# A change to a kernel

A Trainium2 kernel in raw Bass. Each change is traced through the code before it is run; then its result is given, and at the end why.

## The inputs

From the reference program:

~~~python
kernel_name = 'mk_xattn_ffn_d4_seqx_r8_8037a9'
~~~

The reference program's inputs, by name, type and shape:

~~~text
x: float32 [32, 56, 128]
ctx_768: float32 [32, 1500, 96]
mask_BxS2_bf1: bool [32, 1500]
L0_xattn_Wq: float32 [128, 128]
L0_xattn_bq: float32 [128]
L0_xattn_Wkv: float32 [256, 96]
L0_xattn_bkv: float32 [256]
L0_xattn_Wo: float32 [128, 128]
L0_xattn_bo: float32 [128]
L0_ffn_gate_w: float32 [9, 128]
L0_ffn_dyn_gate_w: float32 [8, 64, 128]
L0_ffn_dyn_up_w: float32 [8, 64, 128]
L0_ffn_dyn_down_w: float32 [8, 128, 64]
L0_ffn_sh_gate_w: float32 [1, 256, 128]
L0_ffn_sh_up_w: float32 [1, 256, 128]
L0_ffn_sh_down_w: float32 [1, 128, 256]
L1_xattn_Wq: float32 [128, 1024]
L1_xattn_Wk: float32 [96, 1024]
L1_xattn_Wv: float32 [96, 1024]
L1_xattn_Wo: float32 [1024, 128]
L1_xattn_bo: float32 [128]
L1_ffn_router_w: float32 [4, 128, 4]
L1_ffn_router_b: float32 [4, 4]
L1_ffn_ln_g: float32 [4, 4, 128]
L1_ffn_ln_b: float32 [4, 4, 128]
L1_ffn_w1: float32 [4, 4, 128, 512]
L1_ffn_b1: float32 [4, 4, 512]
L1_ffn_w2: float32 [4, 4, 512, 128]
L1_ffn_b2: float32 [4, 4, 128]
L2_xattn_Wq: float32 [128, 128]
L2_xattn_Wk: float32 [96, 128]
L2_xattn_Wv: float32 [96, 128]
L2_xattn_Wo: float32 [128, 128]
L2_ffn_Wg: float32 [8, 128]
L2_ffn_W1: float32 [8, 256, 128]
L2_ffn_W2: float32 [8, 256, 128]
L2_ffn_W3: float32 [8, 128, 256]
L3_xattn_Wq: float32 [128, 128]
L3_xattn_bq: float32 [128]
L3_xattn_Wk: float32 [96, 128]
L3_xattn_bk: float32 [128]
L3_xattn_Wv: float32 [96, 128]
L3_xattn_bv: float32 [128]
L3_ffn_weight: float32 [128, 128]
L3_ffn_bias: float32 [128]
~~~

## The kernel

This version passes the check below. Parts that the changes do not touch are left out, as marked.

~~~python
from contextlib import ExitStack
import concourse.bass as bass
from concourse import mybir
F32 = mybir.dt.float32
F32R = mybir.dt.float32r
U8 = mybir.dt.uint8
U32 = mybir.dt.uint32
ALU = mybir.AluOpType
ACT = mybir.ActivationFunctionType
AX = mybir.AxisListType
P = 128
D = 128
B, L = 32, 56
S, C = 1500, 96
# ... lines 15 to 17 left out
BANKS, BK = 3, 500
GT = KT // BANKS
CR = C + 2
CO = C + 1
PAIR = 2 * L
NP = B // 2
# ... lines 24 to 27 left out
HEADS = 16
# ... lines 29 to 46 left out
def chain(eng, sem):
    count = [0]
    def link(ins):
        count[0] += 1
        ins.then_inc(sem, 1)
        eng.wait_ge(sem, count[0])
# ... lines 53 to 98 left out
def context_prep(nc, g, ctx_d, mask_d, ctx_t):
    with ExitStack() as ctx:
# ... lines 101 to 112 left out
        def _(sp):
# ... lines 114 to 118 left out
            with sp.Fori(1, NP) as i:
# ... lines 120 to 126 left out
        def _(pe):
            def pair(i, first):
                for h in range(2):
                    pe.wait_ge(loaded[h], 16 * (i + 1))
                    for k in range(BANKS):
                        if not first:
# ... lines 133 to 138 left out
            with pe.Fori(1, NP) as i:
                pair(i, False)
        @block.vector
        def _(dve):
# ... lines 143 to 149 left out
            def pair(i, first):
                for h in range(2):
                    for k in range(BANKS):
                        dve.wait_ge(turned, 6 * i + 3 * h + k + 1)
                        if not first and k == 0:
# ... lines 155 to 157 left out
            with dve.Fori(1, NP) as i:
                pair(i, False)
        @block.scalar
        def _(act):
            act.wait_ge(ones, 1)
            with act.Fori(0, NP) as i:
# ... lines 164 to 169 left out
def renorm(nc, g, name, base, addt=None, scale=None, raw_t=None, norm=True):
    with ExitStack() as ctx:
# ... lines 172 to 203 left out
        def _(dve):
            link = chain(dve, dved)
            for n, a, b in groups:
# ... lines 207 to 213 left out
                if norm:
                    link(dve.tensor_reduce(mu[:, a:b], v, AX.X, ALU.add))
                    link(dve.tensor_scalar(mu[:, a:b], mu[:, a:b], 1.0 / D, None, ALU.mult))
                    link(dve.tensor_tensor(xc[:, a:b, :], v, bc(mu, a, b), ALU.subtract))
# ... lines 218 to 229 left out
        def _(act):
            for n, a, b in groups if raw_t is not None else ():
                act.wait_ge(raw_turned, n + 1)
                act.activation(raw_t[:, a * P:b * P].rearrange("p (t c) -> p t c", c=P), psb[n][:, 0:b - a, :],
                               ACT.Copy).then_inc(raw_kept, 1)
            for n, a, b in groups if norm else ():
                act.wait_ge(back, n + 1)
                act.activation(g.xnt[:, a * P:b * P].rearrange("p (t c) -> p t c", c=P), psb[n][:, 0:b - a, :],
                               ACT.Copy).then_inc(kept, 1)
def attention(nc, g, name, ctx_d, ctx_t, heads, kc, scale, loads, turns, masked, q_bias, o_bias, mask_row, vo_direct):
    hc = heads // kc
    with ExitStack() as outer:
# ... lines 242 to 290 left out
                    if rhs is None:
                        src = lhs()
                        k = src.shape[0]
                        m = pe.transpose(ps[n % 8][0:rows, 0:cols], src, g.ident[0:k, 0:k])
                    else:
                        m = pe.matmul(ps[n % 8][0:rows, 0:cols], lhs(), rhs(), start=True, stop=True)
                    m.then_inc(made, 1)
            @block.vector
            def _(dve):
                for n, (t, v) in enumerate(clears):
                    dve.memset(t, v).then_inc(cleared, 1)
                    dve.wait_ge(cleared, n + 1)
                if heads == HEADS:
                    hm = g.hm8 if kc == 1 else g.hm64
                for n, (_, _, rows, cols, dst, sc) in enumerate(jobs):
                    if n == nturn:
                        dve.wait_ge(kept, nturn) if nturn else None
                        dve.wait_ge(loaded, 16 * len(moves))
                        for q, (dst_w, src_w, w) in enumerate(((wkm, "wkT", CR), (wvm, "wvT", CO))):
                            if q == 1 and vo_direct:
                                continue
                            s4 = tile[src_w][:, :, :].rearrange("p k (o c) -> p k o c", o=1)
                            d4 = dst_w[:, :, :].rearrange("p (k h) c -> p k h c", k=kc)
                            if heads == 1:
                                ins = dve.tensor_copy(d4, s4)
                            else:
                                m4 = hm[:, 0:hc].rearrange("p (k h c) -> p k h c", k=1, c=1)
                                ins = dve.tensor_tensor(d4, s4.broadcast_to([P, kc, hc, w]),
                                                        m4.broadcast_to([P, kc, hc, w]), ALU.mult)
                            ins.then_inc(mixed, 1)
                    dve.wait_ge(made, n + 1)
                    out, src = dst(), ps[n % 8][0:rows, 0:cols]
                    if len(out.shape) == 3:
                        src = src.rearrange("p (a b) -> p a b", a=out.shape[1])
                    dve.tensor_scalar(out, src, sc, None, ALU.mult).then_inc(kept, 1)
        full = heads == HEADS
        gp = 1 if full else 2
        ng = NP // gp
        slots = 2 * gp
        nu = 2 * HEADS * L // P if full else gp
        total = nu * ng
        tg = gp * PAIR
        hq = min(heads, TC // PAIR)
        nq = heads // hq
        width = heads * L if full else P // 2
        with ExitStack() as ctx:
            st = Stage(nc, ctx, name + "m")
            raw = st.sb("raw", [CR, slots, S])
            cxt = st.sb("cxt", [CR, slots, 2, S], F32R)
            cn = st.sb("cn", [NK, slots, KT, CO])
            q32 = st.sb("q32", [CR, TC])
            qhi, qlo = (st.sb(n, [CR, slots, width if full else P], F32R) for n in ("qhi", "qlo"))
            prob = st.sb("prob", [P, 2, S])
            prob_t = st.sb("prob_t", [NK, 2, KT, P])
            bank_max, neg_max = st.sb("bank_max", [P, 2, BANKS]), st.sb("neg_max", [P, 2])
            den, on = st.sb("den", [P, 2]), st.sb("on", [P, 2, CO])
            on_t = st.sb("on_t", [CO, slots, width])
            ps_s = st.ps("ps_s", [P, BANKS, 512])
            ps_t = [st.ps(f"ps_t{n}", [P, 512]) for n in range(2)]
            ps_o, ps_r, ps_q = st.ps("ps_o", [P, 512]), st.ps("ps_r", [P, 512]), st.ps("ps_q", [P, 512])
            ctx_in = [st.sem(f"ctx_in{h}") for h in range(slots)]
            ctxt_in = [st.sem(f"ctxt_in{h}") for h in range(slots)]
            high_made = [st.sem(f"high_made{h}") for h in range(slots)]
            low_made = [st.sem(f"low_made{h}") for h in range(slots)]
            (ones_set, scored, bank_maxed, maxed, exped, turned, kept_dve, kept_act, summed, denned, normed,
             o_turned, o_kept, q_made, q_added, q_kept, projected, out_kept) = (st.sem(x) for x in (
                 "ones_set", "scored", "bank_maxed", "maxed", "exped", "turned", "kept_dve", "kept_act", "summed",
                 "denned", "normed", "o_turned", "o_kept", "q_made", "q_added", "q_kept", "projected", "out_kept"))
            ctx_v = ctx_d.rearrange("b (p t) c -> p b t c", t=KT)
            block = ctx.enter_context(nc.Block())
            def sequences(u):
                u %= nu
                return [u * slots // nu] if full else [2 * u, 2 * u + 1]
            def first_of(u):
                return not full or u % nu % (nu // 2) == 0
            def used(h):
                return (h + 1) * nu // 2 if full else h // 2 + 1
            peel = -(-4 // nu)
            behind = 1 + 3 // nu
            def steps(eng, step):
# ... lines 371 to 385 stand in the diff
                def load(i, first):
                    for h in range(slots):
                        if not first:
                            sp.wait_ge(low_made[h], i)
                        sp.dma_start(raw[:, h, :], ctx_t[bass.ds(slots * i + h, 1), :, :].rearrange("o r s -> (o r) s")
                                     ).then_inc(ctxt_in[h], 16)
                    for h in range(slots):
                        if not first:
                            sp.wait_ge(summed, nu * i - nu + used(h))
                        sp.dma_start(cn[:, h, :, 0:C],
                                     ctx_v[:, bass.ds(slots * i + h, 1), :, :].rearrange("p o t c -> p (o t) c")
                                     ).then_inc(ctx_in[h], 16)
                load(0, True)
                with sp.Fori(1, ng) as i:
                    load(i, False)
                for h in range(slots):
                    sp.wait_ge(ctx_in[h], 16 * ng)
                    sp.wait_ge(ctxt_in[h], 16 * ng)
            @block.gpsimd
# ... lines 405 to 417 stand in the diff
            @block.tensor
            def _(pe):
                def queries(i, q):
                    n = nq * i + q
                    if not isinstance(n, int) or n > 0:
                        pe.wait_ge(q_kept, n)
                    if q == 0 and (not isinstance(i, int) or i > behind):
                        pe.wait_ge(out_kept, i - behind)
                    for h in range(hq):
                        m = pe.matmul(ps_q[0:CR, h * tg:(h + 1) * tg], a_w[:, q * hq + h, :],
                                      g.xnt[:, bass.ds(i * tg, tg)], start=True, stop=True)
                    m.then_inc(q_made, 1)
                def scores(i, u):
                    v = nu * i + u
                    for h in sequences(u) if first_of(u) else ():
                        pe.wait_ge(low_made[h], i + 1)
                    if u == 0:
                        pe.wait_ge(q_kept, nq * (i + 1))
                    for k in range(BANKS):
                        if later(i, u, 0):
                            pe.wait_ge(exped, BANKS * (v - 1) + k + 1)
                        keys = slice(k * BK, (k + 1) * BK)
                        for h in sequences(u):
                            at = (slice(u * P - h * width, (u + 1) * P - h * width)) if full else slice(0, P)
                            for part, w in ((qhi, 0), (qhi, 1), (qlo, 0)):
                                m = pe.matmul(ps_s[:, k, 0:BK], part[:, h, at], cxt[:, h, w, keys],
                                              start=(part is qhi and w == 0 and h == sequences(u)[0]),
                                              stop=(part is qlo and h == sequences(u)[-1]))
                        m.then_inc(scored, 1)
                def turn(i, u, k):
                    v = nu * i + u
                    pe.wait_ge(exped, BANKS * v + k + 1)
                    if k < 2:
                        if later(i, u, 0):
                            pe.wait_ge(*((kept_dve, 2 * v) if k == 0 else (kept_act, v)))
                    else:
                        pe.wait_ge(kept_dve, 2 * v + 1)
                    for q in range(GT):
                        t = k * GT + q
                        m = pe.transpose(ps_t[(BANKS * u + k) % 2][0:NK, q * P:(q + 1) * P],
                                         prob[:, u % 2, t * NK:(t + 1) * NK], g.ident[:])
                    m.then_inc(turned, 1)
                def sums(i, u):
                    v = nu * i + u
                    pe.wait_ge(kept_dve, 2 * v + 2)
                    pe.wait_ge(kept_act, v + 1)
                    for h in sequences(u) if first_of(u) else ():
                        pe.wait_ge(ctx_in[h], 16 * (i + 1 + (u // nu)))
                    if later(i, u, 0):
                        pe.wait_ge(normed, v)
                    hs = sequences(u)
                    part = P // len(hs)
                    for n, h in enumerate(hs):
                        at = slice(n * part, (n + 1) * part)
                        for t in range(KT):
                            m = pe.matmul(ps_o[at, 0:CO], prob_t[:, u % 2, t, at], cn[:, h, t, :],
                                          start=(t == 0), stop=(t == KT - 1))
                    m.then_inc(summed, 1)
                def o_turn(i, u):
                    v = nu * i + u
                    pe.wait_ge(normed, v + 1)
                    if later(i, u, 0):
                        pe.wait_ge(o_kept, v)
                    pe.transpose(ps_r[0:CO, 0:P], on[:, u % 2, :], g.ident[:]).then_inc(o_turned, 1)
                def project(i):
                    pe.wait_ge(o_kept, nu * (i + 1))
                    n = nq * (i + behind + 1)
                    pe.wait_ge(q_kept, min(n, nq * (ng + 1)) if isinstance(i, int) else n)
                    for h in range(heads):
                        m = pe.matmul(ps_q[:, 0:tg], vo[:, h, :], on_t[:, :, h * L:(h + 1) * L],
                                      start=(h == 0), stop=(h == heads - 1))
                    m.then_inc(projected, 1)
                def step(i, u):
                    if live(i, u, 0):
                        scores(i, u)
                    if live(i, u, 1):
                        turn(i, u - 1, 0)
                        turn(i, u - 1, 1)
                    if (u - 4) % nu == nu - 1 and live(i, u, 4):
                        project(i + (u - 4) // nu)
                    if live(i, u, 3):
                        o_turn(i, u - 3)
                    if live(i, u, 0) and u == nu - 1:
                        for q in range(nq):
                            queries(i + 1, q)
                    if live(i, u, 2):
                        sums(i, u - 2)
                    if live(i, u, 1):
                        turn(i, u - 1, 2)
                for q in range(nq):
                    queries(0, q)
                steps(pe, step)
            @block.vector
            def _(dve):
                def queries(i):
                    for q in range(nq):
                        n = nq * i + q
                        src = ps_q[0:CR, 0:hq * tg].rearrange("p (h b l) -> p b h l", h=hq, b=slots)
                        mid = q32[:, 0:hq * tg].rearrange("p (b h l) -> p b h l", b=slots, h=hq)
                        bias = cb[:, q * hq:(q + 1) * hq].rearrange("p (b h l) -> p b h l", b=1, l=1)
                        dve.wait_ge(q_made, n + 1)
                        dve.tensor_tensor(mid, src, bias.broadcast_to([CR, slots, hq, L]), ALU.add
                                          ).then_inc(q_added, 1)
                        if full:
                            cols = slice(q * hq * L, (q + 1) * hq * L)
                            views = [(qhi[:, :, cols], qlo[:, :, cols], q32[:, 0:hq * tg].rearrange(
                                "p (b c) -> p b c", b=slots))]
                        else:
                            views = [tuple(x[:, h::2, P // 2 * h:P // 2 * h + L] for x in (qhi, qlo)) +
                                     (q32[:, 0:tg].rearrange("p (b c) -> p b c", b=slots)[:, h::2, :],)
                                     for h in range(2)]
                        dve.wait_ge(q_added, (1 + len(views)) * n + 1)
                        for hi, _, x in views:
                            dve.tensor_copy(hi, x).then_inc(q_added, 1)
                        dve.wait_ge(q_added, (1 + len(views)) * (n + 1))
                        for m, (hi, lo, x) in enumerate(views):
                            ins = dve.tensor_tensor(lo, x, hi.bitcast(F32), ALU.subtract)
                        ins.then_inc(q_kept, 1)
                def maxima(i, u):
                    s = u % 2
                    v = nu * i + u
                    for k in range(BANKS):
                        dve.wait_ge(scored, BANKS * v + k + 1)
                        dve.tensor_reduce(bank_max[:, s, k:k + 1], ps_s[:, k, 0:BK], AX.X, ALU.max
                                          ).then_inc(bank_maxed, 1)
                    dve.wait_ge(bank_maxed, BANKS * (v + 1))
                    dve.tensor_reduce(neg_max[:, s:s + 1], bank_max[:, s, :], AX.X, ALU.max, negate=True
                                      ).then_inc(maxed, 1)
                def keep(i, u, k):
                    v = nu * i + u
                    dve.wait_ge(turned, BANKS * v + k + 1)
                    if later(i, u, 1):
                        dve.wait_ge(summed, v - 1)
                    dve.tensor_copy(prob_t[:, u % 2, k * GT:(k + 1) * GT, :],
                                    ps_t[(BANKS * u + k) % 2][0:NK, :].rearrange("p (t r) -> p t r", t=GT)
                                    ).then_inc(kept_dve, 1)
                def normalise(i, u):
                    s = u % 2
                    v = nu * i + u
                    dve.wait_ge(summed, v + 1)
                    dve.reciprocal(den[:, s:s + 1], ps_o[:, C:CO]).then_inc(denned, 1)
                    dve.wait_ge(denned, v + 1)
                    if later(i, u, 1):
                        dve.wait_ge(o_turned, v - 1)
                    dve.tensor_scalar(on[:, s, :], ps_o[:, 0:CO], den[:, s:s + 1], None, ALU.mult
                                      ).then_inc(normed, 1)
                def step(i, u):
                    if live(i, u, 0):
                        maxima(i, u)
                    if live(i, u, 1):
                        keep(i, u - 1, 0)
# ... lines 569 to 574 stand in the diff
                dve.memset(qlo[:].bitcast(F32), 0.0).then_inc(ones_set, 1)
# ... lines 576 to 584 stand in the diff
                    act.wait_ge(maxed, v + 1)
                    if later(i, u, 1):
                        act.wait_ge(turned, BANKS * (v - 1))
                    for k in range(BANKS):
                        act.activation(prob[:, s, k * BK:(k + 1) * BK], ps_s[:, k, 0:BK], ACT.Exp,
                                       bias=neg_max[:, s:s + 1]).then_inc(exped, 1)
                def keep(i, u):
                    v = nu * i + u
                    act.wait_ge(turned, BANKS * (v + 1))
                    if later(i, u, 1):
                        act.wait_ge(summed, v - 1)
                    act.activation(prob_t[:, u % 2, 2 * GT:KT, :],
                                   ps_t[(BANKS * u + 2) % 2][0:NK, :].rearrange("p (t r) -> p t r", t=GT),
                                   ACT.Copy).then_inc(kept_act, 1)
                def o_keep(i, u):
                    v = nu * i + u
                    act.wait_ge(o_turned, v + 1)
                    if u % nu == 0 and (not isinstance(i, int) or v > 0):
                        act.wait_ge(projected, i + u // nu)
                    flat = on_t[:].rearrange("p b c -> p (b c)")
                    act.activation(flat[:, u % nu * P:(u % nu + 1) * P], ps_r[0:CO, 0:P], ACT.Copy
                                   ).then_inc(o_kept, 1)
                def out(i):
                    act.wait_ge(projected, i + 1)
                    act.activation(g.addt[:, bass.ds(i * tg, tg)], ps_q[:, 0:tg], ACT.Identity,
                                   bias=ob[:, 0:1]).then_inc(out_kept, 1)
                def step(i, u):
                    if live(i, u, 0):
                        exps(i, u)
                    if (u - 4) % nu == nu - 1 and live(i, u, 4):
                        out(i + (u - 4) // nu)
                    if live(i, u, 3):
# ... lines 617 to 622 stand in the diff
        return x.rearrange("(h k d) c -> k h d c", h=HEADS, k=2)[part]
    return x.rearrange("(h k d) -> k h d", h=HEADS, k=2)[part]
def col(x):
    return x.rearrange("(p o) -> p o", o=1)
def spread(x, n):
    return x.rearrange("p (t o) -> p t o", o=1).broadcast_to([P, NT, n])
def logits(nc, g, name, xt, experts, w_dram, b_dram, w_turned, out):
    with ExitStack() as ctx:
        st = Stage(nc, ctx, name)
        raw, w, bias = st.sb("raw", [16, D]), st.sb("w", [D, experts]), st.sb("bias", [1, experts])
        psw, psl = st.ps("psw", [P, 512]), st.ps("psl", [P, NT, experts])
        loaded, turned, kept, made, done = (st.sem(x) for x in ("loaded", "turned", "kept", "made", "done"))
        n_in = 1 + (b_dram is not None)
        block = ctx.enter_context(nc.Block())
        @block.sync
        def _(sp):
            if b_dram is not None:
                sp.dma_start(bias[:], b_dram.rearrange("(o e) -> o e", o=1)).then_inc(loaded, 16)
            sp.dma_start(w[:] if w_turned else raw[0:experts, :], w_dram).then_inc(loaded, 16)
            sp.wait_ge(loaded, 16 * n_in)
        @block.tensor
        def _(pe):
            pe.wait_ge(loaded, 16 * n_in)
            if not w_turned:
                pe.transpose(psw[:, 0:experts], raw[0:experts, :], g.ident[0:experts, 0:experts]).then_inc(turned, 1)
                pe.wait_ge(kept, 1)
            for t in range(NT):
                if b_dram is not None:
                    pe.matmul(psl[:, t, :], g.ones[0:1, :], bias[:], start=True, stop=False)
                m = pe.matmul(psl[:, t, :], xt[:, t * P:(t + 1) * P], w[:], start=b_dram is None, stop=True)
            m.then_inc(made, 1)
        @block.vector
        def _(dve):
            if not w_turned:
                dve.wait_ge(turned, 1)
                dve.tensor_copy(w[:], psw[:, 0:experts]).then_inc(kept, 1)
            dve.wait_ge(made, 1)
            dve.tensor_copy(out, psl[:, :, :]).then_inc(done, 1)
def turn_weights(nc, g, name, experts, src, dst):
    with ExitStack() as ctx:
        st = Stage(nc, ctx, name)
        ps = [st.ps(f"ps{n}", [P, 512]) for n in range(4)]
        made, kept = st.sem("made"), st.sem("kept")
        block = ctx.enter_context(nc.Block())
        @block.tensor
        def _(pe):
            for n in range(4):
                for t in range(4 * n, min(4 * n + 4, NT)):
                    m = pe.transpose(ps[n][0:experts, (t % 4) * P:(t % 4 + 1) * P], src[:, t, :], g.ident[:])
                m.then_inc(made, 1)
        @block.vector
        def _(dve):
            for n in range(4):
                a, b = 512 * n, min(512 * n + 512, T)
                dve.wait_ge(made, n + 1)
                dve.tensor_copy(dst[0:experts, a:b], ps[n][0:experts, 0:b - a]).then_inc(kept, 1)
def route_mixer(nc, g, full, gw):
    with ExitStack() as ctx:
        st = Stage(nc, ctx, "mixer")
        t8 = lambda n: st.sb(n, [P, NT, 8])
        t1 = lambda n: st.sb(n, [P, NT])
        dyn, top, ptop, idx = t8("dyn"), t8("top"), t8("ptop"), st.sb("idx", [P, NT, 8], U32)
        idxf, mag, hot, alive, e1, e2, e3, rw, mask = (t8(n) for n in (
            "idxf", "mag", "hot", "alive", "e1", "e2", "e3", "rw", "mask"))
        s1, s2, csum, valid = t1("s1"), t1("s2"), t1("csum"), t1("valid")
        w9, carry = st.sb("w9", [P, NT, 9]), st.sb("carry", [P, NT, 8])
        ps = st.ps("ps", [P, 512])
        pst = st.ps("pst", [P, 512])
        dved, asked, exped, masked, counted = (st.sem(x) for x in ("dved", "asked", "exped", "masked", "counted"))
        block = ctx.enter_context(nc.Block())
        exps = []
        @block.vector
        def _(dve):
            link = chain(dve, dved)
            def exp(tile):
                exps.append(tile)
                dve.wait_ge(exped, len(exps))
            def tt(out, a, b, op):
                link(dve.tensor_tensor(out, a, b, op))
            def ask(ins):
                ins.then_inc(asked, 1)
            link(dve.tensor_copy(dyn[:], full[:, :, 0:8]))
# ... lines 705 to 717 left out
            ask(dve.tensor_tensor(ptop[:], top[:], top[:, :, 0:1].broadcast_to([P, NT, 8]), ALU.subtract))
# ... lines 719 to 725 left out
            for k in range(4):
# ... lines 727 to 732 left out
                link(dve.tensor_tensor(e1[:], thr, dyn[:], ALU.subtract))
# ... lines 734 to 749 left out
                link(dve.tensor_tensor(alive[:], alive[:], hot[:], ALU.subtract))
# ... lines 751 to 764 left out
            link(dve.tensor_copy(w9[:, :, 8:9], full[:, :, 8:9]))
            link(dve.tensor_reduce(s1[:], w9[:], AX.X, ALU.max))
            ask(dve.tensor_tensor(w9[:], w9[:], spread(s1[:], 9), ALU.subtract))
# ... lines 768 to 786 left out
def route_top2(nc, g, name, lg, experts, of_probs, w, wsum):
    with ExitStack() as ctx:
# ... lines 789 to 796 left out
        def _(dve):
            link = chain(dve, dved)
            if of_probs:
                link(dve.memset(v[:], -1.0))
                link(dve.tensor_reduce(s1[:], lg, AX.X, ALU.max))
                dve.tensor_tensor(v[:, :, 0:experts], lg, spread(s1[:], experts), ALU.subtract).then_inc(asked, 1)
# ... lines 803 to 816 left out
            if not of_probs:
                dve.tensor_tensor(v[:, :, 0:2], top[:, :, 0:2], top[:, :, 0:1].broadcast_to([P, NT, 2]),
                                  ALU.subtract).then_inc(asked, 1)
# ... lines 820 to 835 left out
def gated_mlp(nc, g, name, packs, up_srcs, down_srcs, pick, experts, gwt):
    with ExitStack() as outer:
        so = Stage(nc, outer, name)
        wg, wu, wd = (so.sb(n, [P, packs, D]) for n in ("wg", "wu", "wd"))
        with ExitStack() as ctx:
            st = Stage(nc, ctx, name + "w")
            raw = [st.sb(f"raw{n}", [P, packs, D]) for n in range(2)] + [st.sb("raw2", [P, packs * P])]
            ps = [st.ps(f"ps{n}", [P, 512]) for n in range(8)]
            loaded, made, kept = st.sem("loaded"), st.sem("made"), st.sem("kept")
            jobs = [(raw[w][:, k, :], (wg, wu)[w][:, k, :]) for w in range(2) for k in range(packs)]
            jobs += [(raw[2][:, k * P:(k + 1) * P], wd[:, k, :]) for k in range(packs)]
# ... lines 847 to 849 left out
            def _(sp):
                for w, k, n, src in up_srcs:
                    sp.dma_start(raw[w][:, k:k + n, :], src.rearrange("(k p) d -> p k d", p=P)).then_inc(loaded, 16)
                for k, n, src in down_srcs:
                    sp.dma_start(raw[2][:, k * P:(k + n) * P].rearrange("d (e i) -> d e i", e=src.shape[0]),
# ... lines 855 to 868 left out
        with ExitStack() as ctx:
# ... lines 870 to 877 left out
            def _(pe):
# ... lines 879 to 883 left out
                def chunk(c, first):
                    x = g.xnt[:, bass.ds(c * TC, TC)]
                    for k in range(packs):
                        n = packs * c + k
                        if not first or k >= 2:
                            pe.wait_ge(silued, n - 1)
                        pe.matmul(ps_g[k % 2][:, 0:TC], wg[:, k, :], x, start=True, stop=True).then_inc(gated, 1)
                        if not first or k >= 2:
# ... lines 892 to 895 left out
                        if k == 1 and not first:
# ... lines 897 to 901 left out
                with pe.Fori(1, NC) as c:
                    chunk(c, False)
            @block.scalar
            def _(act):
                def chunk(c, first):
                    for k in range(packs):
                        n = packs * c + k
                        act.wait_ge(gated, n + 1)
                        if not first or k >= 2:
# ... lines 911 to 913 left out
                    act.activation(g.addt[:, bass.ds(c * TC, TC)], ps_y[:, 0:TC], ACT.Copy).then_inc(kept, 1)
                chunk(0, True)
                with act.Fori(1, NC) as c:
                    chunk(c, False)
            @block.vector
            def _(dve):
                def chunk(c, first):
                    for k in range(packs):
# ... lines 922 to 927 left out
                        if not first or k >= 2:
# ... lines 929 to 932 left out
                with dve.Fori(1, NC) as c:
                    chunk(c, False)
ME, MF = 4, 4
def moe_layer(nc, g, name, w1_d, w2_d, b1_d, b2_d, lg_d, lb_d, gwt):
    with ExitStack() as ctx:
# ... lines 938 to 957 left out
        def _(pe):
            pe.wait_ge(loaded, 96)
            def chunk(c, first):
                def down(e, k):
                    n = 16 * c + 4 * e + k
                    pe.wait_ge(gelued, n + 1)
                    if k == 0 and not (first and e < 2):
# ... lines 965 to 967 left out
                for e in range(ME):
                    m = 4 * c + e
                    if not (first and e < 2):
                        pe.wait_ge(wkept, m - 1)
                    pe.wait_ge(scaled, m + 1)
                    for k in range(MF):
                        n = 16 * c + 4 * e + k
                        if not (first and e == 0 and k < 2):
# ... lines 976 to 985 left out
            with pe.Fori(1, NC) as c:
                chunk(c, False)
        @block.scalar
        def _(act):
            act.wait_ge(loaded, 96)
            def chunk(c, first):
                for e in range(ME):
                    for k in range(MF):
                        n = 16 * c + 4 * e + k
                        act.wait_ge(upped, n + 1)
                        if not (first and e == 0 and k < 2):
# ... lines 997 to 1000 left out
            with act.Fori(1, NC) as c:
                chunk(c, False)
        @block.vector
        def _(dve):
            dve.wait_ge(loaded, 96)
            def scale(c, e, first):
                m = 4 * c + e
                if not (first and e < 2):
# ... lines 1009 to 1011 left out
            def chunk(c, first):
                scale(c, 0, first)
                for e in range(ME):
                    m = 4 * c + e
                    if e + 1 < ME:
                        scale(c, e + 1, first)
# ... lines 1018 to 1031 left out
            with dve.Fori(1, NC) as c:
                chunk(c, False)
def mx_linear(nc, g, w_d, b_d):
    with ExitStack() as ctx:
# ... lines 1036 to 1051 left out
        def _(dve):
            link = chain(dve, dved)
            def quantise(x, n):
# ... lines 1055 to 1070 left out
                link(dve.tensor_tensor(r, s, y, ALU.subtract))
                link(dve.tensor_scalar(r, r, 0.5, None, ALU.is_ge))
                link(dve.tensor_tensor(s, s, r, ALU.subtract))
# ... lines 1074 to 1108 left out
def build(nc, a, out):
    with ExitStack() as ctx:
# ... lines 1111 to 1121 left out
        with ExitStack() as c2:
            s2 = Stage(nc, c2, "load")
# ... lines 1124 to 1288 left out
~~~

## The check

Each version is built for the chip and then run in the instruction-level simulator with its race detector on. The run must end, and the outputs must be finite and agree with the reference within bounds. A version can fail by a data race, a semaphore race, a deadlock, NaN or inf, wrong values, a read of memory that it has not written, or a refusal by the build. The simulator fills memory that was never written with NaN and refuses most reads of bytes that still belong to an earlier tile. The race detector takes semaphore waits and drains, with what follows from them, as order. Queue order serves between TensorE's matmuls and transposes, except in the row-tile case below; on another engine it does not order a compute instruction's write after an earlier compute instruction's read, whatever the distance. It also counts as data races, when nothing orders them, two engines on one PSUM bank and 32-partition quadrant, reads included; two matmuls from different row tiles of one tiling mode into one bank and quadrant; and two Pool instructions in which different Q7 cores both read or both write the same 16 partitions, the cores being counted from each operand's start partition. A wait on an engine's compute instruction covers its earlier compute instructions. Most reads of SBUF or PSUM bytes last written under another tensor's name are refused, padding included.

## Change 1, to the kernel above

~~~diff
--- before.py
+++ after.py
@@ -371,15 +371,22 @@
                 for i in range(peel):
                     for u in range(nu):
                         step(i, u)
-                with eng.Fori(peel, ng) as i:
+                with eng.Fori(peel, ng if full else ng - 1) as i:
                     for u in range(nu):
                         step(i, u)
+                if not full:
+                    for u in range(nu):
+                        step(ng - 1, u)
                 for u in range(4):
                     step(ng, u)
             def live(i, u, lag):
                 return not isinstance(i, int) or 0 <= nu * i + u - lag < total
             def later(i, u, lag):
                 return not isinstance(i, int) or nu * i + u - lag > 0
+            def low_part(eng, i, h):
+                eng.wait_ge(high_made[h], i + 1)
+                eng.tensor_tensor(cxt[:, h, 1, :], raw[:, h, :], cxt[:, h, 0, :].bitcast(F32), ALU.subtract
+                                  ).then_inc(low_made[h], 1)
             @block.sync
             def _(sp):
                 sp.wait_ge(ones_set, 3)
@@ -405,13 +412,13 @@
             def _(pool):
                 def split(i, first):
                     for h in range(slots):
-                        pool.wait_ge(ctxt_in[h], 16 * (i + 1))
-                        if not first:
-                            pool.wait_ge(scored, BANKS * (nu * i - nu + used(h)))
-                        pool.tensor_copy(cxt[:, h, 0, :], raw[:, h, :]).then_inc(high_made[h], 1)
-                        pool.wait_ge(high_made[h], i + 1)
-                        pool.tensor_tensor(cxt[:, h, 1, :], raw[:, h, :], cxt[:, h, 0, :].bitcast(F32), ALU.subtract
-                                           ).then_inc(low_made[h], 1)
+                        if full:
+                            pool.wait_ge(ctxt_in[h], 16 * (i + 1))
+                            if not first:
+                                pool.wait_ge(scored, BANKS * (nu * i - nu + used(h)))
+                            pool.tensor_copy(cxt[:, h, 0, :], raw[:, h, :]).then_inc(high_made[h], 1)
+                        if full or h % 2:
+                            low_part(pool, i, h)
                 split(0, True)
                 with pool.Fori(1, ng) as i:
                     split(i, False)
@@ -569,6 +576,8 @@
                         keep(i, u - 1, 1)
                     if live(i, u, 0) and u == nu - 1:
                         queries(i + 1)
+                    if not full and live(i, u, -nu):
+                        low_part(dve, i + 1, 2 * u)
                     if live(i, u, 2):
                         normalise(i, u - 2)
                 dve.memset(qhi[:].bitcast(F32), 0.0).then_inc(ones_set, 1)
@@ -576,9 +585,16 @@
                 dve.memset(cn[:, :, :, C:CO], 1.0).then_inc(ones_set, 1)
                 dve.wait_ge(ones_set, 2)
                 queries(0)
+                if not full:
+                    for u in range(nu):
+                        low_part(dve, 0, 2 * u)
                 steps(dve, step)
             @block.scalar
             def _(act):
+                def high_part(i, u):
+                    for h in sequences(u):
+                        act.wait_ge(ctxt_in[h], 16 * (i + 1))
+                        act.activation(cxt[:, h, 0, :], raw[:, h, :], ACT.Copy).then_inc(high_made[h], 1)
                 def exps(i, u):
                     s = u % 2
                     v = nu * i + u
@@ -617,6 +633,11 @@
                         o_keep(i, u - 3)
                     if live(i, u, 1):
                         keep(i, u - 1)
+                    if not full and live(i, u, -nu):
+                        high_part(i + 1, u)
+                if not full:
+                    for u in range(nu):
+                        high_part(0, u)
                 steps(act, step)
 def head_rows(x, part):
     if len(x.shape) == 2:
~~~

### Trace

1. The hunks in order.
 - `steps`: for `not full` the Fori becomes (peel, ng - 1), and group ng - 1 is issued as static steps.
 - `low_part`: new helper that waits `high_made[h]`, reads `raw` and `cxt[:, h, 0, :]`, writes `cxt[:, h, 1, :]`, and increments `low_made[h]`.
 - Pool `split`: for `not full`, the waits on `ctxt_in` and `scored` and the high copy are gone; only odd h keeps `low_part`.
 - DVE `step`: `low_part(dve, i + 1, 2 * u)` is placed between `queries` and `normalise`, with a prologue for group 0 at h = 0 and 2.
 - ACT: `high_part` for both h of a unit, at the end of `step`, with a prologue for group 0.

2. Constants with heads other than 16: gp = 2, ng = 16 // 2 = 8, slots = 4, nu = 2, total = 16, peel = 2, behind = 2. `sequences(0)` = [0, 1] and `sequences(1)` = [2, 3]. The call lines are left out, but the code carries a distinct `heads == 1` path and `not full` branches, so this variant is taken to be used. With `full` the hunks reproduce the old order.

3. Does the loop split cover every group once? Static i = 0, 1; Fori 2..6; static 7; then the tail `step(8, u)` for u = 0..3. `live(i, u, -nu)` tests 2i + u + 2 < 16. At i = 6 in the Fori it is true and gives group 7, which exists. At i = 7 it is 16 + u, false. At i = 8 it is false as well. Each slot therefore gets eight high parts and eight low parts. The counts agree.

4. Could ACT overwrite `cxt[:, h, 0, :]` while PE still reads it, now that Pool's `scored` wait is gone? ACT `step(i, u)` runs `exps(i, u)` first, with `act.wait_ge(maxed, v + 1)`. DVE issues that increment after `dve.wait_ge(scored, BANKS * v + k + 1)` for k = 0..2 and after its wait on `bank_maxed`. Scores of unit (i, u) over slots 2u and 2u + 1 are thus complete before `high_part(i + 1, u)`. Earlier readers in `low_part` are ordered through `low_made`, which the scores waited on. Closed by the `maxed` wait.

5. The low half: DVE waits `high_made[h]` at i + 1 before reading the high half, and ACT produced that after waiting `ctxt_in[h]`, so `raw` is loaded as well. Pool's odd slots take the same wait. Slots are disjoint, so the DVE and Pool writes do not overlap. Each `low_made[h]` has one producing engine: DVE for even h, Pool for odd h. SP reloads `raw[:, h]` only after `sp.wait_ge(low_made[h], i)`, which covers the ACT read through `high_made`. No race appears here.

6. Legality: the new ACT copy reads fp32 SBUF and writes F32R SBUF over CR = 98 partitions starting at 0. The DVE subtract has both SBUF inputs starting at partition 0, so the Trainium skill's warning about two inputs in different quadrants (VectorE: DVE Perf Modes) does not apply. Pool touches no PSUM. No buffer grows.

7. Now the waits across engines. `low_part` formerly blocked only Pool; on DVE it blocks everything behind it, including `normalise(i, u - 2)`. Question: can `high_made` for group i + 1 depend on that normalise?

8. First trip, DVE `step(0, 0)`: `low_part(dve, 1, 0)` waits `high_made[0]` >= 2. ACT `high_part(1, 0)` waits `ctxt_in[0]` >= 32. SP's `load(1)` issues that raw DMA after `low_made[0]` >= 1, given by the DVE prologue. `load(0)` had no waits. It proceeds. `step(0, 1)` needs slots 2 and 3 of the same `load(1)` raw loop, whose waits are `low_made[h]` >= 1; these are met by the prologue and Pool's `split(0)`. ACT's `keep(0, 0)`, ahead of that high part, needs PE's `turn(0, 0, 2)`, which needs `kept_dve` >= 1 from DVE `keep(0, 0, 0)`, ahead of the DVE low part. It proceeds.

9. Next trip, DVE `step(1, 0)`: `maxima(1, 0)`, the keeps of unit 1, then `low_part(dve, 2, 0)`, waiting `high_made[0]` >= 3. Only ACT `high_part(2, 0)` supplies it, after `ctxt_in[0]` >= 16 * 3 = 48. The third raw load of slot 0 is in SP's `load(2)`.

10. SP issues in program order, and before `load(2)` it must finish `load(1)`, second loop: `sp.wait_ge(summed, nu * i - nu + used(h))`. With i = 1, h = 0 and 1 give 2 - 2 + 1 = 1; h = 2 and 3 give 2. So SP stands at `summed` >= 2 before any raw DMA of `load(2)`.

11. `summed` reaches 1 from `sums` of unit 0, in PE `step(1, 0)`, and 2 from unit 1, in PE `step(1, 1)` as `sums(1, -1)`. For that call v = 1 and `later(1, -1, 0)` is 1 > 0, so PE waits `normed` >= 1. Even earlier in the same PE step, `o_turn(1, -2)` (v = 0) waits `normed` >= 1 too.

12. `normed` reaches 1 from DVE `normalise(1, -2)`, unit 0. Its place is `if live(i, u, 2): normalise(i, u - 2)` in DVE `step(1, 0)`: 2 + 0 - 2 = 0 is live, and `step(0, u)` is not live for lag 2. That line stands after the new `low_part` in the same step.

13. Cycle: DVE `low_part(2, 0)` waits for ACT `high_part(2, 0)`; ACT waits for SP's `load(2)` raw slot 0; SP waits for `summed` = 2; PE waits for `normed` = 1; DVE would give that only past `low_part(2, 0)`. Can another path break it? `normed` is incremented only in `normalise`, and SP is the sole issuer of the raw loads. Was any of the third load issued early? No, since `load(1)`'s `cn` waits precede it in program order. The cycle does not depend on timing.

14. Does something fail before that point? The accesses up to DVE `step(1, 0)` are those of steps 4 and 5, ordered by waits. The old arrangement let Pool wait for the raw load while DVE went on to `normalise`, so its chain was not closed.

15. Weighing: ranges, memory order and operands close. The certain fault is the five-engine wait cycle at DVE `step(1, 0)` of the non-full attention, met on every schedule. The forecast is a deadlock, with DVE held at `high_made[0]` >= 3 and SP at `summed` >= 2.

Verdict before the run: it deadlocks (chance of passing: 4 in 100).

### Result

The version deadlocked.

~~~text
DeadlockException: Deadlock detected!
simulate(): machine quiescent with 22 timeline(s) still parked — deadlock:
  core 0 I-16944: parked on SemWait { wait: SyncWait { sync_type: semaphore, id: 109, ant_name: Some("a3m_high_made1"), wait_mode: sem_ge_reg, wait_value: None, wait_reg: Some("Pool_tmp_16941") }, receive_overhead_ns: 35 }
  core 0 I-17120: parked on SemWait { wait: SyncWait { sync_type: semaphore, id: 126, ant_name: Some("a3m_normed"), wait_mode: sem_ge_imm, wait_value: Some(1), wait_reg: None }, receive_overhead_ns: 29 }
  core 0 I-17677: parked on SemWait { wait: SyncWait { sync_type: semaphore, id: 108, ant_name: Some("a3m_high_made0"), wait_mode: sem_ge_imm, wait_value: Some(3), wait_reg: None }, receive_overhead_ns: 7 }
[cut]
~~~

## Trying a fix

Steps 9 to 13 found this fault. `a3m_high_made0` at 3 is DVE's wait in `low_part(2, 0)`, `a3m_normed` at 1 is PE's; the Pool line and SP's wait, cut away, follow. SP must issue raw loads before the older group's `cn` waits, freeing ACT too.

~~~diff
--- before.py
+++ after.py
@@ -391,5 +391,5 @@
             def _(sp):
                 sp.wait_ge(ones_set, 3)
-                def load(i, first):
+                def load_raw(i, first):
                     for h in range(slots):
                         if not first:
@@ -397,4 +397,5 @@
                         sp.dma_start(raw[:, h, :], ctx_t[bass.ds(slots * i + h, 1), :, :].rearrange("o r s -> (o r) s")
                                      ).then_inc(ctxt_in[h], 16)
+                def load_cn(i, first):
                     for h in range(slots):
                         if not first:
@@ -403,7 +404,11 @@
                                      ctx_v[:, bass.ds(slots * i + h, 1), :, :].rearrange("p o t c -> p (o t) c")
                                      ).then_inc(ctx_in[h], 16)
-                load(0, True)
-                with sp.Fori(1, ng) as i:
-                    load(i, False)
+                load_raw(0, True)
+                load_raw(1, False)
+                load_cn(0, True)
+                with sp.Fori(1, ng - 1) as i:
+                    load_raw(i + 1, False)
+                    load_cn(i, False)
+                load_cn(ng - 1, False)
                 for h in range(slots):
                     sp.wait_ge(ctx_in[h], 16 * ng)
~~~

Raw group i + 1 now follows only the `cn` loads of group i - 1, whose `summed` >= 2i precondition becomes 2i - 2. PE reaches that before `scored` lets DVE and ACT into step (i, 0). Moving `low_part` alone would leave ACT's `high_part(3, 0)` blocking `out(0)`, which PE's `queries(3)` awaits. Each slot still gets ng loads of each kind. The full variant also changes order; its waits close no cycle. A hidden race remains the chief risk. Chance of passing: 86 in 100.

The patched version passed the check.

The pass confirms that issuing raw loads a group ahead of the `cn` loads breaks the cycle; it was not run on a chip. It does not test the forecast's second cycle through `out(0)`, since `low_part` was not moved. The patch cures the fault and keeps the change whole. It adds an order: in the loop, `load_cn(i, False)` now queues behind `low_made[h]` >= i + 1, in the full variant as well.

## Why change 1 failed

The rule comes from the code: each stream stops at its `wait_ge`, so a wait may stand ahead of work only if nothing that satisfies it needs that work. A chip would hang too, likely, since the Trainium skill (Debugging Trainium Hangs) names an unsatisfiable set of semaphore waits as a cause of hangs; not run.

The trace in hindsight. The forecast was right, and by the real cause. Step 13 decided it, with the places found in steps 9 to 12. Of the four links, DVE's and PE's are printed in the message. ACT's wait on `ctxt_in[0]` and SP's wait on `summed` are not among the printed lines and rest on the code; the pass of the patched version, which moves just SP's loads, bears them out. Step 2 took the non-full branch on a guess because the call lines are left out; DVE's wait at an immediate 3 settles it, since with `full` only Pool waits on that semaphore, at 1 or at a register value. Step 15's "five-engine" is a miscount: the cycle of step 13 runs through four engines, DVE, ACT, SP and PE; Pool is held up by it but is no link of it.

To carry over. When a wait is put into an engine's in-order stream, follow back everything that must happen before it is met, the earlier waits on each stream on the way included, such as those ahead of a load on its issuing queue. If any of it needs something that the same engine gives only after that wait, the waits close a cycle.
